# A change to a kernel

A Trainium2 kernel in raw Bass. Each change is traced through the code before it is run; then its result is given, and at the end why.

## The inputs

The reference program's inputs, by name, type and shape:

~~~text
x: float32 [32, 32, 128]
cond_1024: float32 [32, 128]
L0_cond_Wx: float32 [128, 128]
L0_cond_Wh: float32 [128, 128]
L0_cond_b: float32 [128]
L0_ffn_norm_scale: float32 [128]
L0_ffn_wg: float32 [128, 16]
L0_ffn_bg: float32 [16]
L0_ffn_w1: float32 [16, 128, 256]
L0_ffn_b1: float32 [16, 256]
L0_ffn_w2: float32 [16, 128, 128]
L0_ffn_b2: float32 [16, 128]
~~~

## The kernel

This version passes the check below. Parts that the changes do not touch are left out, as marked.

~~~python
import concourse.bass as bass
from concourse import mybir
from contextlib import ExitStack
def adaln_rnn_moe_kernel(nc, x, cond, wx, wh, b, norm_scale, wg, bg, w1, b1, w2, b2, out):
    F32 = mybir.dt.float32
    F32R = mybir.dt.float32r
    U32 = mybir.dt.uint32
    ALU = mybir.AluOpType
    ACT = mybir.ActivationFunctionType
    AX = mybir.AxisListType
    N, T, D = x.shape
    E, H, I2 = w1.shape
    P = 128
    W = 512
    K = 4
    LIMIT, EPS = 7.0, 1e-05
    TL = P // N
    NT = N * T // P
    NG = 4
    EG = E // NG
    NP = E // 2
    CHUNKS = [2, 2, 4]
    NC = len(CHUNKS)
    TILE0 = [sum(CHUNKS[:c]) for c in range(NC + 1)]
    EXPERTS = [W // (n * P) for n in CHUNKS]
    UNIT0 = [sum(E // r for r in EXPERTS[:c]) for c in range(NC + 1)]
    NU = UNIT0[NC]
    WARM, WARM_START, WARM_GAP = 512, 5, 256
    WARM_R, WARM_R_START = 128, 4
    LAG = 4
    POOL_LAG = 2
    ACT_DEPTH, SUM_DEPTH = 6, 5
    GROUP0 = list(range(CHUNKS[0])) + list(range(CHUNKS[0], NT + 1, 2))
    W1_AHEAD, W1_SHARED = 5, 3
    XW_TILES = W // P
    NQ = NT // 2
    PW = 2 * P
    STEP_SLOTS = 2
    W1_AT = 2
    HEAD = TL * CHUNKS[0]
    STATS = [None] + [(TL * 2 * (q + 1) - 1 - HEAD) // STEP_SLOTS + 1 for q in range(1, NQ)]
    RSTD = [None] + [v + 1 for v in STATS[1:]]
    GATES, GATES_T = [[k] + [v + 2 + k for v in STATS[1:]] for k in (0, 1)]
    ROWS_OUT = [UNIT0[c + 1] + LAG + 2 for c in range(NC - 1)] + [None]
    GATE_HALF = [2, 0, 1, 2]
    GATE_GROUPS = 4
    EQ = E // GATE_GROUPS
    ctx = ExitStack()
    with ctx:
        def sb(name, shape, dt=F32):
            return ctx.enter_context(nc.sbuf_tensor(name, shape, dt))
        def pb(name):
            return ctx.enter_context(nc.psum_tensor(name, [P, W], F32))
        def sem(name):
            return ctx.enter_context(nc.semaphore(name))
# ... lines 56 to 59 left out
        b1_sb = sb("b1_sb", [E, I2])
        wg_sb = sb("wg_sb", [H, E])
        bg_sb = sb("bg_sb", [P, E])
        b2_sb = sb("b2_sb", [E, H])
        w1_sb = sb("w1_sb", [H, E, I2])
        w2_sb = sb("w2_sb", [P, E, H])
        warm = sb("warm", [P, WARM], mybir.dt.bfloat16)
        warm_r = sb("warm_r", [P, WARM_R], F32R)
        ident = sb("ident", [P, P])
        zeros = sb("zeros", [P, P])
        ones = sb("ones", [P, 1])
        neg_half = sb("neg_half", [P, 1])
        euler = sb("euler", [P, 2, K - 1])
        limit_col = sb("limit_col", [P, 1])
# ... lines 74 to 83 left out
        xn = sb("xn", [H, NT * P])
        xn_hi = sb("xn_hi", [H, NT * P], F32R)
# ... lines 86 to 101 left out
        gate_rows = nc.dram_tensor("gate_rows", [NQ, E, PW], F32)
# ... lines 103 to 108 left out
        psA = [pb("psA0"), pb("psA1")]
        psB = [pb("psB0"), pb("psB1")]
        psX, psY, psR, psM = pb("psX"), pb("psY"), pb("psR"), pb("psM")
        rows_loaded = sem("rows_loaded")
        x0_loaded = sem("x0_loaded")
        x1_loaded = sem("x1_loaded")
        x_loaded = sem("x_loaded")
        wx_loaded = sem("wx_loaded")
        wh_loaded = sem("wh_loaded")
        b1_loaded = sem("b1_loaded")
        wg_loaded = sem("wg_loaded")
        bg_loaded = sem("bg_loaded")
        b2_loaded = sem("b2_loaded")
        w1_loaded = [sem(f"w1_loaded{g}") for g in range(NG)]
        w2_loaded = [sem(f"w2_loaded{g}") for g in range(NG)]
        warm_ready = sem("warm_ready")
        ident_ready = sem("ident_ready")
        consts_ready = sem("consts_ready")
        x_t = sem("x_t")
        xT_ready = sem("xT_ready")
        wg_ready = sem("wg_ready")
        w1_ready = sem("w1_ready")
        w1_half_ready = sem("w1_half_ready")
        w1_hi_ready = sem("w1_hi_ready")
        m_mm = sem("m_mm")
        raw_mm = sem("raw_mm")
        raw_read = sem("raw_read")
        m_read = sem("m_read")
        step_mm = sem("step_mm")
        step_done = sem("step_done")
# ... lines 139 to 141 left out
        xn_hi_ready = sem("xn_hi_ready")
        xn_ready = sem("xn_ready")
# ... lines 144 to 149 left out
        x_mm = sem("x_mm")
        x_read = sem("x_read")
        a_mm = sem("a_mm")
        b_mm = sem("b_mm")
# ... lines 154 to 157 left out
        lin_done = sem("lin_done")
        act_done = sem("act_done")
# ... lines 160 to 172 left out
        def cols(c):
            return slice(TILE0[c] * P, TILE0[c + 1] * P)
        def tiles(c):
            return slice(TILE0[c], TILE0[c + 1])
        def group_tiles(g):
            return range(GROUP0[g], GROUP0[g + 1])
        def group_cols(g, at=0):
            return slice(at + GROUP0[g] * P, at + GROUP0[g + 1] * P)
        def last_group(c):
            return GROUP0.index(TILE0[c + 1]) - 1
        def pair_tiles(q):
            return range(2 * q, 2 * q + 2)
        def pair_group(q):
            return GROUP0.index(2 * q + 2) - 1
        def first_pair(c):
            return TILE0[c] // 2
        def unit(u):
            c = max(k for k in range(NC) if UNIT0[k] <= u)
            return c, (u - UNIT0[c]) * EXPERTS[c], EXPERTS[c]
        def part(c, k):
            return slice(k * CHUNKS[c] * P, (k + 1) * CHUNKS[c] * P)
        def width(u):
            c, e0, r = unit(u)
            return r * CHUNKS[c] * P
        def pieces(u):
            h = W // 2
            return [slice(0, h), slice(h, W)] if u == NU - 1 else [slice(0, width(u))]
        def y_end_bank(k):
            return psM if k else psR
        def gate_block(u, o):
            c, e0, r = unit(u)
            k = GATE_HALF[first_pair(c)]
            if r > 1:
                return gate_cols[:, k, e0:e0 + r, :]
            return gate_cols[:, k + o.start // PW:k + o.stop // PW, e0, :]
        def by_pair(t):
            return t.rearrange("p (r n) -> p r n", n=PW)
        def gates_here(eng, u):
            c, e0, r = unit(u)
            for q in range(first_pair(c), first_pair(c + 1)):
                for k in range(e0 // EQ, (e0 + r - 1) // EQ + 1):
                    eng.wait_ge(cols_loaded[q][k], 16)
        def w1_low_count(p, a):
            return p + 1 if p < W1_SHARED else 2 * p - W1_SHARED + a + 1
        def steps_at(u, slot):
            t = HEAD + STEP_SLOTS * u + slot
            return [t] if slot < STEP_SLOTS and t < T else []
        def step_psum(t):
            if t < TL:
                return psY[:, t * N:(t + 1) * N]
            k = t % (TL * XW_TILES)
            return psR[:, k * N:(k + 1) * N]
        def at(table, v):
            return [k for k, w in enumerate(table) if w is not None and w == v]
        def psM_turn(what):
            order = ["rows", "b1"] + [(k, g) for g in range(last_group(0) + 1) for k in ("stats", "rstd")]
            later = []
            for q in range(1, NQ):
                g = pair_group(q)
                later += [(STATS[q], 1, ("stats", g)), (RSTD[q], 2, ("rstd", g))]
            order += [k[2] for k in sorted(later, key=lambda k: k[:2])]
            return order.index(what) + 1
        def psX_turn(what):
            later = [(GATES_T[q], 1, ("gates", q)) for q in range(NQ)]
            later += [(ROWS_OUT[c], 2, ("out", c)) for c in range(NC - 1)]
            order = ["x"] + [k[2] for k in sorted(later, key=lambda k: k[:2])]
            return order.index(what) + 1
        def store_end(eng, k, s):
            ts = slice(NT - 4 + 2 * k, NT - 2 + 2 * k)
            eng.dma_start(out_v[s][:, ts, :], y_sb[s * N:(s + 1) * N, ts, :]).then_inc(stored, 16)
        @block.sync
        def _(sp):
            sp.dma_start(rows[0:N, :], cond).then_inc(rows_loaded, 16)
            sp.dma_start(x_sb[:, 0:TL, :], x[:, 0:TL, :]).then_inc(x0_loaded, 16)
            sp.dma_start(wx_sb[:, :], wx).then_inc(wx_loaded, 16)
            sp.dma_start(wh_sb[:, :], wh).then_inc(wh_loaded, 16)
            sp.dma_start(x_sb[:, TL:4 * TL, :], x[:, TL:4 * TL, :]).then_inc(x1_loaded, 16)
            sp.dma_start(wg_sb[:, :], wg).then_inc(wg_loaded, 16)
            for g in range(NG):
                ge = slice(g * EG, (g + 1) * EG)
                sp.dma_start(w1_sb[:, ge, :], w1_v[:, ge, :]).then_inc(w1_loaded[g], 16)
                if g == 0:
                    sp.dma_start(b1_sb[:, :], b1).then_inc(b1_loaded, 16)
                    sp.dma_start(x_sb[:, 4 * TL:T, :], x[:, 4 * TL:T, :]).then_inc(x_loaded, 16)
                if g == 1:
                    sp.dma_start(bg_sb[:, :], bg.partition_broadcast(P)).then_inc(bg_loaded, 16)
# ... lines 259 to 262 left out
            def spread_gates(q):
                qc = slice(q * PW, (q + 1) * PW)
                sp.wait_ge(x_read, psX_turn(("gates", q)))
                sp.dma_start(gate_rows[q, :, :], gT[:, qc]).then_inc(rows_written, 16)
                sp.wait_ge(rows_written, 16 * (q + 1))
                if GATE_HALF[q] in GATE_HALF[:q]:
                    sp.wait_ge(actg_done, UNIT0[1])
                for k in range(GATE_GROUPS):
                    es = slice(k * EQ, (k + 1) * EQ)
                    sp.dma_start(gate_cols[:, GATE_HALF[q], es, :],
                                 gate_rows[q, es, :].partition_broadcast(P)).then_inc(cols_loaded[q][k], 16)
            def store_rows(c):
                for s in range(TL):
                    sp.dma_start(out_v[s][:, tiles(c), :], y_sb[s * N:(s + 1) * N, tiles(c), :]).then_inc(stored, 16)
# ... lines 277 to 287 left out
            for s in range(TL // 2, TL):
                store_end(sp, 1, s)
            sp.wait_ge(stored, 16 * TL * (NC + 1))
        @block.gpsimd
        def _(pool):
            chain = [0]
            def link(ins):
                chain[0] += 1
                ins.then_inc(pool_chain, 1)
                pool.wait_ge(pool_chain, chain[0])
            link(nc.gpsimd.memset(zeros[:, :], 0.0))
            nc.gpsimd.affine_select(out=ident[:, :], in_=zeros[:, :], compare_op=ALU.not_equal, fill=1.0, base=0,
# ... lines 300 to 305 left out
            nc.gpsimd.iota(iota_e[:, :], pattern=[[1, E]], base=0, channel_multiplier=0,
                           allow_small_or_imprecise_dtypes=True).then_inc(consts_ready, 1)
            pool.wait_ge(consts_ready, 1)
            def power_rstd(g):
                ts = group_tiles(g)
                pool.wait_ge(m_read, psM_turn(("stats", g)))
                nc.gpsimd.tensor_tensor(rstd[:, ts.start:ts.stop], meansq[:, ts.start:ts.stop],
                                        neg_half[:, :].to_broadcast([P, len(ts)]), ALU.pow).then_inc(rstd_ready, 1)
            def power_expo(q):
                tq = slice(2 * q, 2 * q + 2)
                pool.wait_ge(top_ready, q + 1)
                chain[0] += 1
                nc.gpsimd.tensor_tensor(expo[:, tq, 1:K], euler[:, :, :], diff[:, tq, 1:K],
                                        ALU.pow).then_inc(pool_chain, 1)
            def place_expo(q):
                pool.wait_ge(pool_chain, chain[0])
                pool.wait_ge(index_ready, q + 1)
                tq = slice(2 * q, 2 * q + 2)
                nc.gpsimd.tensor_tensor(hot[:, tq, :, :], hot[:, tq, :, :],
                                        expo[:, tq, :].rearrange("p j (o k) -> p j o k", o=1)
                                        .to_broadcast([P, 2, E, K]), ALU.mult).then_inc(hot_ready, 1)
            def xn_low(g):
                pool.wait_ge(xn_hi_ready, g - CHUNKS[0] + 1)
                nc.gpsimd.tensor_tensor(xn_lo[:, group_cols(g)], xn[:, group_cols(g)],
                                        xn_hi[:, group_cols(g)].bitcast(F32), ALU.subtract).then_inc(xn_ready, 1)
            def w1_low(p, a):
                pool.wait_ge(w1_hi_ready, 2 * p + a + 1)
                pe_ = slice(2 * p, 2 * p + 2)
                nc.gpsimd.tensor_tensor(w1_lo[:, pe_, a, :], w1_sb[:, pe_, a::2], w1_hi[:, pe_, a, :].bitcast(F32),
                                        ALU.subtract).then_inc(w1_half_ready, 1)
            def add_residuals(q):
                qc = slice(q * PW, (q + 1) * PW)
                pool.wait_ge(step_done, 2 * TL * (q + 1))
                pool.wait_ge(x_read, psX_turn("x"))
                nc.gpsimd.tensor_tensor(xT[:, qc], xT[:, qc], hT[:, N + q * PW:N + (q + 1) * PW],
                                        ALU.add).then_inc(xh_ready, 1)
            def gate_product(u):
                pool.wait_ge(act_done, u + 1)
                gates_here(pool, u)
                if u >= SUM_DEPTH:
                    pool.wait_ge(y_mm, u - SUM_DEPTH + 1)
                w = slice(0, width(u))
                nc.gpsimd.tensor_tensor(by_pair(actg[:, u % SUM_DEPTH, w]), by_pair(act[:, u % ACT_DEPTH, w]),
                                        gate_block(u, w), ALU.mult).then_inc(actg_done, 1)
# ... lines 350 to 372 left out
        def _(acte):
# ... lines 374 to 376 left out
            nc.scalar.activation(act[:, 0, 0:1], zeros[:, 0:1], ACT.Gelu_apprx_sigmoid)
            def tanh(t):
                acte.wait_ge(step_mm, t + 1)
                nc.scalar.activation(hT[:, (t + 1) * N:(t + 2) * N], step_psum(t), ACT.Tanh,
                                     bias=b_col[:, 0:1]).then_inc(step_done, 1)
            def w1_high(k):
                p, a = k // 2, k % 2
                pe_ = slice(2 * p, 2 * p + 2)
                acte.wait_ge(w1_loaded[2 * p // EG], 16)
                nc.scalar.activation(w1_hi[:, pe_, a, :], w1_sb[:, pe_, a::2], ACT.Copy).then_inc(w1_hi_ready, 1)
            def square(g):
                acte.wait_ge(step_done, TL * GROUP0[g + 1])
                nc.scalar.activation(sq[:, group_cols(g)], hT[:, group_cols(g, N)], ACT.Square).then_inc(sq_ready, 1)
            def copy_gates(q):
                m = psX_turn(("gates", q))
                acte.wait_ge(x_mm, m)
                nc.scalar.activation(gT[:, q * PW:(q + 1) * PW], psX[0:E, 0:PW], ACT.Copy).then_inc(x_read, 1)
            def copy_rows(c):
                m = psX_turn(("out", c))
                acte.wait_ge(x_mm, m)
                nc.scalar.activation(y_sb[:, tiles(c), :].rearrange("p j d -> p (j d)"), psX[:, 0:CHUNKS[c] * P],
                                     ACT.Copy).then_inc(x_read, 1)
# ... lines 399 to 410 left out
            for u in range(NU):
                for c in at(ROWS_OUT, u - 1):
                    copy_rows(c)
                c, e0, r = unit(u)
                if u == 0:
                    acte.wait_ge(m_read, psM_turn("b1"))
                acte.wait_ge(a_mm, u + 1)
                for k in range(r):
                    if k == 1:
                        for t in steps_at(u, 0):
                            tanh(t)
                    o = part(c, k)
                    last = nc.scalar.activation(psA[u % 2][:, o], psA[u % 2][:, o], ACT.Relu, scale=-1.0,
                                                bias=lim_b1a[:, e0 + k:e0 + k + 1])
                last.then_inc(relu_done, 1)
                acte.wait_ge(relu_done, u + 1)
                w = width(u)
                nc.scalar.activation(psA[u % 2][:, 0:w], psA[u % 2][:, 0:w], ACT.Gelu_apprx_sigmoid, scale=-1.0,
                                     bias=limit_col[:, :]).then_inc(swish_done, 1)
                for t in steps_at(u, 1):
                    tanh(t)
                for q in at(GATES_T, u):
                    copy_gates(q)
                for q in at(STATS, u + 1):
                    square(pair_group(q))
                if u + W1_AHEAD < NP:
                    w1_high(2 * (u + W1_AHEAD))
# ... lines 438 to 441 left out
            acte.wait_ge(out_mm, 2)
            nc.scalar.activation(y_sb[:, NT - 2, :], psA[1][:, 0:P], ACT.Copy).then_inc(rows_ready, 1)
            acte.wait_ge(rows_ready, 2)
            acte.wait_ge(last_rows, 1)
# ... lines 446 to 448 left out
        def _(dve):
            chain = [0]
            def link(ins):
                chain[0] += 1
                ins.then_inc(dve_chain, 1)
                dve.wait_ge(dve_chain, chain[0])
            def stats(g):
                ts = group_tiles(g)
                n = len(ts)
                dve.wait_ge(m_mm, psM_turn(("stats", g)))
                mean = nc.vector.tensor_scalar(meansq[:, ts.start:ts.stop], psM[:, 0:n], 1.0 / H, EPS, ALU.mult,
                                               ALU.add)
                if g < CHUNKS[0]:
                    mean.then_inc(m_read, 1)
                else:
                    copy_raw(ts, psM).then_inc(m_read, 1)
            def copy_raw(ts, bank):
                return nc.vector.tensor_copy(raw[:, ts.start:ts.stop, :], bank[:, 16:16 + len(ts) * E]
                                             .rearrange("p (j e) -> p j e", e=E))
            def normalise(g):
                m = psM_turn(("rstd", g))
                dve.wait_ge(m_mm, m)
                nc.vector.scalar_tensor_tensor(xn[:, group_cols(g)], hT[:, group_cols(g, N)], b_col[:, 1:2],
                                               psM[:, 0:len(group_tiles(g)) * P], ALU.mult, ALU.mult).then_inc(m_read, 1)
                dve.wait_ge(m_read, m)
                hi = nc.vector.tensor_copy(xn_hi[:, group_cols(g)], xn[:, group_cols(g)])
                if g >= CHUNKS[0]:
                    hi.then_inc(xn_hi_ready, 1)
                    return
                link(hi)
                nc.vector.tensor_tensor(xn_lo[:, group_cols(g)], xn[:, group_cols(g)],
                                        xn_hi[:, group_cols(g)].bitcast(F32), ALU.subtract).then_inc(xn_ready, 1)
            def mark(ins):
                chain[0] += 1
                ins.then_inc(dve_chain, 1)
            def settled():
                dve.wait_ge(dve_chain, chain[0])
            def route_logits(q):
                dve.wait_ge(rstd_ready, pair_group(q) + 1)
                for j in pair_tiles(q):
                    last = nc.vector.scalar_tensor_tensor(logits[:, j, :], raw[:, j, :], rstd[:, j:j + 1], bg_sb[:, :],
                                                          ALU.mult, ALU.add)
                mark(last)
            def route_top(q):
                settled()
                for j in pair_tiles(q):
                    last = nc.vector.max(top[:, j, :], logits[:, j, :])
                mark(last)
            def route_index(q):
                settled()
                ts = slice(2 * q, 2 * q + 2)
                nc.vector.tensor_tensor(diff[:, ts, :], top[:, ts, 0:K], top[:, ts, 0:1].to_broadcast([P, 2, K]),
                                        ALU.subtract).then_inc(top_ready, 1)
                for j in pair_tiles(q):
                    last = nc.vector.max_index(top_i[:, j, :], top[:, j, :], logits[:, j, :])
                mark(last)
            def route_float(q):
                settled()
                mark(nc.vector.tensor_copy(top_f[:, 2 * q:2 * q + 2, :], top_i[:, 2 * q:2 * q + 2, 0:K]))
            def route_hot(q):
                settled()
                ts = slice(2 * q, 2 * q + 2)
                nc.vector.tensor_tensor(
                    hot[:, ts, :, :],
                    iota_e[:, :].rearrange("p (a e o) -> p a e o", a=1, o=1).to_broadcast([P, 2, E, K]),
                    top_f[:, ts, :].rearrange("p j (o k) -> p j o k", o=1).to_broadcast([P, 2, E, K]),
                    ALU.is_equal).then_inc(index_ready, 1)
            def gates_sum(q):
                dve.wait_ge(hot_ready, q + 1)
                ts = slice(2 * q, 2 * q + 2)
                nc.vector.tensor_reduce(gate_sum[:, ts, :], hot[:, ts, :, :], AX.X, ALU.add)
                mark(nc.vector.tensor_reduce(den[:, ts], expo[:, ts, :], AX.X, ALU.add))
            def gates_inverse(q):
                settled()
                mark(nc.vector.reciprocal(inv[:, 2 * q:2 * q + 2], den[:, 2 * q:2 * q + 2]))
            def gates_scale(q):
                settled()
                ts = slice(2 * q, 2 * q + 2)
                nc.vector.tensor_tensor(
                    gates[:, ts, :], gate_sum[:, ts, :],
                    inv[:, ts].rearrange("p (j o) -> p j o", o=1).to_broadcast([P, 2, E]),
                    ALU.mult).then_inc(scale_done, 1)
            def close_gates(q):
                gates_sum(q)
                gates_inverse(q)
                gates_scale(q)
            def w1_low(p):
                pe_ = slice(2 * p, 2 * p + 2)
                dve.wait_ge(w1_hi_ready, 2 * p + 1)
                nc.vector.tensor_tensor(w1_lo[:, pe_, 0, :], w1_sb[:, pe_, 0::2], w1_hi[:, pe_, 0, :].bitcast(F32),
                                        ALU.subtract).then_inc(w1_ready, 1)
            def add_h(c):
                dve.wait_ge(y_mm, UNIT0[c + 1])
                dve.wait_ge(xh_ready, first_pair(c + 1))
                nc.vector.tensor_tensor(yT[:, cols(c)], xT[:, cols(c)], psY[:, 0:CHUNKS[c] * P],
                                        ALU.add).then_inc(yT_ready, 1)
            nc.vector.memset(warm[:, :], 0.0).then_inc(warm_ready, 1)
            nc.vector.memset(warm_r[:, :].bitcast(F32), 0.0).then_inc(warm_ready, 1)
            dve.wait_ge(m_mm, psM_turn("rows"))
            nc.vector.tensor_copy(hT[:, 0:N], psM[:, 0:N])
            nc.vector.tensor_copy(b_col[:, :], psM[:, N:N + 2]).then_inc(m_read, 1)
            dve.wait_ge(x_t, 1)
            nc.vector.tensor_copy(xT[:, 0:P], psB[0][:, 0:P]).then_inc(xT_ready, 1)
            dve.wait_ge(x_t, 2)
            nc.vector.tensor_copy(xT[:, P:2 * P], psB[0][:, P:2 * P]).then_inc(xT_ready, 1)
            dve.wait_ge(m_read, psM_turn("rows"))
            dve.wait_ge(wg_loaded, 16)
            nc.vector.tensor_scalar(wg_scaled[:, :], wg_sb[:, :], b_col[:, 1:2], None, ALU.mult).then_inc(wg_ready, 1)
            dve.wait_ge(m_mm, psM_turn("b1"))
            nc.vector.tensor_scalar(lim_b1a[:, :], psM[:, 0:E], -1.0, LIMIT, ALU.mult, ALU.add)
            nc.vector.tensor_scalar(one_b1b[:, :], psM[:, E:2 * E], 1.0, None, ALU.add).then_inc(m_read, 1)
            stats(0)
            dve.wait_ge(x_t, 3)
            nc.vector.tensor_copy(xT[:, 2 * P:4 * P], psB[1][:, 0:2 * P]).then_inc(xT_ready, 1)
            w1_low(0)
            normalise(0)
            stats(1)
            dve.wait_ge(raw_mm, 1)
            copy_raw(pair_tiles(0), psB[0]).then_inc(raw_read, 1)
            normalise(1)
            dve.wait_ge(consts_ready, 1)
            dve.wait_ge(bg_loaded, 16)
            route_logits(0)
            route_top(0)
            route_index(0)
            route_float(0)
            route_hot(0)
            w1_low(1)
            for v in range(NU):
                for c in range(NC - 1):
                    if v == UNIT0[c + 1] + LAG:
                        add_h(c)
                for q in at(RSTD, v - 1):
                    normalise(pair_group(q))
                if v < NU:
                    c, e0, r = unit(v)
                    dve.wait_ge(b_mm, v + 1)
                    for k in range(r):
                        o = part(c, k)
                        last = nc.vector.tensor_scalar(lin[:, v % 2, o], psB[v % 2][:, o],
                                                       one_b1b[:, e0 + k:e0 + k + 1], LIMIT + 1.0, ALU.add, ALU.min)
                    last.then_inc(lin_done, 1)
                for q in at(STATS, v):
                    stats(pair_group(q))
                if v:
                    for q in at(GATES, v):
                        close_gates(q)
                if v < NU:
                    dve.wait_ge(lin_done, v + 1)
                    dve.wait_ge(swish_done, v + 1)
                    if v >= ACT_DEPTH:
                        dve.wait_ge(actg_done, v - ACT_DEPTH + 1)
                    w = width(v)
                    nc.vector.scalar_tensor_tensor(act[:, v % ACT_DEPTH, 0:w], lin[:, v % 2, 0:w], 1.0 - LIMIT,
                                                   psA[v % 2][:, 0:w], ALU.max, ALU.mult).then_inc(act_done, 1)
                if v == 0:
                    dve.wait_ge(x_mm, psX_turn("x"))
                    nc.vector.tensor_copy(xT[:, 4 * P:NT * P], psX[:, 0:(NT - 4) * P]).then_inc(x_read, 1)
                    w1_low(2)
                    close_gates(0)
                for q in at(RSTD, v):
                    route_logits(q)
                    route_top(q)
                    route_index(q)
                    route_float(q)
                    route_hot(q)
            u = NU - 1
            dve.wait_ge(act_done, NU)
            gates_here(dve, u)
            dve.wait_ge(y_mm, u - SUM_DEPTH + 1)
# ... lines 619 to 627 left out
            dve.wait_ge(out_mm, 3)
            nc.vector.tensor_copy(y_sb[:, NT - 1, :], psB[0][:, 0:P]).then_inc(last_rows, 1)
        @block.tensor
        def _(pe):
            def turn(what):
                if psM_turn(what) > 1:
                    pe.wait_ge(m_read, psM_turn(what) - 1)
            def transpose_x(j, bank, k):
                for s in range(TL):
                    o = k * P + s * N
                    last = nc.tensor.transpose(bank[:, o:o + N], x_sb[:, j * TL + s, :], ident[0:N, 0:N])
                return last
            def x_wx(j, n):
                if j < XW_TILES:
                    pe.wait_ge(xT_ready, 1 if j == 0 else 2 if j == 1 else 3)
                else:
                    pe.wait_ge(x_read, psX_turn("x"))
                k = j % XW_TILES
                bank = psY if j == 0 else psR
                nc.tensor.matmul(bank[:, k * P:(k + n) * P], wx_sb[:, :], xT[:, j * P:(j + n) * P], start=True,
                                 stop=True, skip_group_check=True)
            def step(t):
                if t:
                    pe.wait_ge(step_done, t)
                if t == XW_TILES * TL:
                    x_wx(XW_TILES, NT - XW_TILES)
                nc.tensor.matmul(step_psum(t), wh_sb[:, :], hT[:, t * N:(t + 1) * N], start=False, stop=True,
                                 skip_group_check=True).then_inc(step_mm, 1)
            def sums(g):
                pe.wait_ge(sq_ready, g + 1)
                turn(("stats", g))
                for k, j in enumerate(group_tiles(g)):
                    last = nc.tensor.matmul(psM[:, k:k + 1], sq[:, j * P:(j + 1) * P], ones[:, :], start=True, stop=True)
                return last
            def raw_logits(ts, bank):
                for k, j in enumerate(ts):
                    last = nc.tensor.matmul(bank[:, 16 + k * E:16 + (k + 1) * E], hT[:, N + j * P:N + (j + 1) * P],
                                            wg_scaled[:, :], start=True, stop=True)
                return last
            def lay_rstd(g):
                pe.wait_ge(rstd_ready, g + 1)
                turn(("rstd", g))
                for k, j in enumerate(group_tiles(g)):
                    last = nc.tensor.transpose(psM[:, k * P:(k + 1) * P], rstd[:, j:j + 1].to_broadcast([P, P]),
                                               ident[:, :])
                last.then_inc(m_mm, 1)
            def keep_warm(n, w=WARM_GAP):
                for _ in range(n):
                    nc.tensor.matmul(psA[1][:, 0:w], warm[:, 0:P], warm[:, 0:w], start=True, stop=True)
            def turn_x(what):
                if psX_turn(what) > 1:
                    pe.wait_ge(x_read, psX_turn(what) - 1)
            def transpose_gates(q):
                pe.wait_ge(scale_done, q + 1)
                turn_x(("gates", q))
                for k, j in enumerate(pair_tiles(q)):
                    last = nc.tensor.transpose(psX[0:E, k * P:(k + 1) * P], gates[:, j, :], ident[:, :])
                last.then_inc(x_mm, 1)
            def up(u, a, bank, done):
                c, e0, r = unit(u)
                for k in range(r):
                    o = bank[:, part(c, k)]
                    for m, (w, x_part) in enumerate(((w1_hi, xn_hi), (w1_lo, xn_hi), (w1_hi, xn_lo))):
                        last = nc.tensor.matmul(o, w[:, e0 + k, a, :], x_part[:, cols(c)], start=(m == 0), stop=(m == 2))
                last.then_inc(done, 1)
            def y_parts(c):
                if c < NC - 1:
                    return [(slice(0, CHUNKS[c] * P), psY[:, 0:CHUNKS[c] * P])]
                return [(slice(k * PW, (k + 1) * PW), y_end_bank(k)[:, 0:PW]) for k in range(2)]
            def down(u):
                c, e0, r = unit(u)
                n = CHUNKS[c] * P
                if u == UNIT0[c]:
                    if c == 0:
                        pe.wait_ge(b2_loaded, 16)
                    elif c < NC - 1:
                        pe.wait_ge(yT_ready, c)
                    else:
                        pe.wait_ge(m_read, psM_turn(("rstd", pair_group(NQ - 1))))
                    pe.wait_ge(x_read, psX_turn(("gates", first_pair(c + 1) - 1)))
                    for o, y in y_parts(c):
                        nc.tensor.matmul(y, b2_sb[:, :], gT[:, cols(c)][:, o], start=True, stop=False)
                pe.wait_ge(actg_done, u + 1)
                if c == 0:
                    pe.wait_ge(w2_loaded[(e0 + r - 1) // EG], 16)
                for k in range(r):
                    for o, y in y_parts(c):
                        a = part(c, k) if r > 1 else o
                        last = nc.tensor.matmul(y, w2_sb[:, e0 + k, :], actg[:, u % SUM_DEPTH, a],
                                                start=False, stop=(e0 + k == E - 1))
                last.then_inc(y_mm, 1)
            def down_half(u, k):
                c, e0, r = unit(u)
                o = slice(k * PW, (k + 1) * PW)
                if u < NU - 1:
                    pe.wait_ge(actg_done, u + 1)
                else:
                    pe.wait_ge(actg_tail, k + 1)
                ins = nc.tensor.matmul(y_end_bank(k)[:, 0:PW], w2_sb[:, e0, :], actg[:, u % SUM_DEPTH, o],
                                       start=False, stop=(u == NU - 1))
                if u == NU - 1:
                    ins.then_inc(y_end, 1)
            def rows_end(k):
                pe.wait_ge(yT_ready, NC + k)
                for i in range(2):
                    j = NT - 4 + 2 * k + i
                    bank = psB[0] if k + i == 2 else psA[k]
                    last = nc.tensor.transpose(bank[:, (1 - k) * i * P:(1 - k) * i * P + P], yT[:, j * P:(j + 1) * P],
                                               ident[:, :])
                    if k or i:
                        last.then_inc(out_mm, 1)
            def transpose_out(c):
                pe.wait_ge(yT_ready, c + 1)
                turn_x(("out", c))
                for k in range(CHUNKS[c]):
                    j = TILE0[c] + k
                    last = nc.tensor.transpose(psX[:, k * P:(k + 1) * P], yT[:, j * P:(j + 1) * P], ident[:, :])
                last.then_inc(x_mm, 1)
            pe.wait_ge(warm_ready, 1)
            keep_warm(WARM_START, WARM)
            pe.wait_ge(warm_ready, 2)
            for _ in range(WARM_R_START):
                nc.tensor.matmul(psA[1][:, 0:WARM_R], warm_r[:, 0:P], warm_r[:, :], start=True, stop=True)
            pe.wait_ge(ident_ready, 1)
            pe.wait_ge(rows_loaded, 48)
            nc.tensor.transpose(psM[:, 0:N + 2], rows[:, :], ident[0:N + 2, 0:N + 2]).then_inc(m_mm, 1)
            pe.wait_ge(x0_loaded, 16)
            transpose_x(0, psB[0], 0).then_inc(x_t, 1)
            keep_warm(1)
            pe.wait_ge(wx_loaded, 16)
            pe.wait_ge(wh_loaded, 16)
            pe.wait_ge(m_read, psM_turn("rows"))
            x_wx(0, 1)
            for t in range(HEAD):
                step(t)
                if t == 0:
                    keep_warm(3)
                elif t == 1:
                    pe.wait_ge(x1_loaded, 16)
                    transpose_x(1, psB[0], 1).then_inc(x_t, 1)
                elif t == 2:
                    transpose_x(2, psB[1], 0)
                    keep_warm(1)
                elif t == 3:
                    x_wx(1, 1)
                    keep_warm(1)
                elif t == TL:
                    pe.wait_ge(b1_loaded, 16)
                    turn("b1")
                    for a in range(2):
                        last = nc.tensor.transpose(psM[:, a * E:(a + 1) * E], b1_sb[:, a::2], ident[0:E, 0:E])
                    last.then_inc(m_mm, 1)
                    keep_warm(2)
                elif t == TL + 1:
                    pe.wait_ge(consts_ready, 1)
                    sums(0).then_inc(m_mm, 1)
                    keep_warm(2)
                elif t == TL + 2:
                    transpose_x(3, psB[1], 1).then_inc(x_t, 1)
                    keep_warm(1)
                else:
                    lay_rstd(0)
                    keep_warm(2)
            sums(1).then_inc(m_mm, 1)
            pe.wait_ge(wg_ready, 1)
            raw_logits(pair_tiles(0), psB[0]).then_inc(raw_mm, 1)
            pe.wait_ge(x_loaded, 16)
            transpose_x(4, psX, 0)
            lay_rstd(1)
            x_wx(2, XW_TILES - 2)
            transpose_x(5, psX, 1)
            for v in range(NU):
                if v < NU:
                    c, e0, r = unit(v)
                    if c == 0:
                        pe.wait_ge(w1_ready if v < W1_SHARED else w1_half_ready, w1_low_count(v, 0))
                    if v == UNIT0[c]:
                        pe.wait_ge(xn_ready, last_group(c) + 1)
                    if v >= 2:
                        pe.wait_ge(act_done, v - 1)
                    up(v, 0, psA[v % 2], a_mm)
                    for t in steps_at(v, 0):
                        step(t)
                    for q in at(GATES_T, v):
                        transpose_gates(q)
                    if v == 0:
                        transpose_x(6, psX, 2)
                        transpose_x(7, psX, 3).then_inc(x_mm, 1)
                    for q in at(STATS, v):
                        sums(pair_group(q))
                        raw_logits(pair_tiles(q), psM).then_inc(m_mm, 1)
                    if v >= 2:
                        pe.wait_ge(lin_done, v - 1)
                    if v == 0:
                        pe.wait_ge(raw_read, 1)
                    if c == 0:
                        pe.wait_ge(w1_half_ready, w1_low_count(v, 1))
                    up(v, 1, psB[v % 2], b_mm)
                for t in steps_at(v, 1):
                    step(t)
                if v >= LAG:
                    down(v - LAG)
                for q in at(RSTD, v):
                    lay_rstd(pair_group(q))
                for c in at(ROWS_OUT, v):
                    transpose_out(c)
            rest = range(NU - LAG, NU)
            for u in rest:
                down_half(u, 0)
# ... lines 837 to 841 left out
_INS = ["x", "cond_1024", "L0_cond_Wx", "L0_cond_Wh", "L0_cond_b", "L0_ffn_norm_scale", "L0_ffn_wg", "L0_ffn_bg",
        "L0_ffn_w1", "L0_ffn_b1", "L0_ffn_w2", "L0_ffn_b2"]
def kernel(**inputs):
# ... lines 845 to 850 left out
    for name in _INS:
        a = _np.ascontiguousarray(inputs[name])
        arrays[f"in_{name}"] = a
        args.append(nc.dram_tensor(f"in_{name}", a.shape, _mybir.dt.from_np(a.dtype), kind="ExternalInput").ap())
    out = nc.dram_tensor("out", inputs["x"].shape, _mybir.dt.float32, kind="ExternalOutput").ap()
# ... lines 856 to 859 left out
~~~

## The check

Each version is built for the chip and then run in the instruction-level simulator with its race detector on. The run must end, and the outputs must be finite and agree with the reference within bounds. A version can fail by a data race, a semaphore race, a deadlock, NaN or inf, wrong values, a read of memory that it has not written, or a refusal by the build. The simulator fills memory that was never written with NaN and refuses most reads of bytes that still belong to an earlier tile. The race detector takes semaphore waits and drains, with what follows from them, as order. Queue order serves between TensorE's matmuls and transposes, except in the row-tile case below; on another engine it does not order a compute instruction's write after an earlier compute instruction's read, whatever the distance. It also counts as data races, when nothing orders them, two engines on one PSUM bank and 32-partition quadrant, reads included; two matmuls from different row tiles of one tiling mode into one bank and quadrant; and two Pool instructions in which different Q7 cores both read or both write the same 16 partitions, the cores being counted from each operand's start partition. A wait on an engine's compute instruction covers its earlier compute instructions. Most reads of SBUF or PSUM bytes last written under another tensor's name are refused, padding included.

## Change 1, to the kernel above

~~~diff
--- before.py
+++ after.py
@@ -25,8 +25,7 @@
     EXPERTS = [W // (n * P) for n in CHUNKS]
     UNIT0 = [sum(E // r for r in EXPERTS[:c]) for c in range(NC + 1)]
     NU = UNIT0[NC]
-    WARM, WARM_START, WARM_GAP = 512, 5, 256
-    WARM_R, WARM_R_START = 128, 4
+    WARM, WARM_START, WARM_GAP = 512, 7, 256
     LAG = 4
     POOL_LAG = 2
     ACT_DEPTH, SUM_DEPTH = 6, 5
@@ -63,8 +62,7 @@
         b2_sb = sb("b2_sb", [E, H])
         w1_sb = sb("w1_sb", [H, E, I2])
         w2_sb = sb("w2_sb", [P, E, H])
-        warm = sb("warm", [P, WARM], mybir.dt.bfloat16)
-        warm_r = sb("warm_r", [P, WARM_R], F32R)
+        warm = nc.const_aps.tensor(1.0, [P, WARM], mybir.dt.bfloat16)
         ident = sb("ident", [P, P])
         zeros = sb("zeros", [P, P])
         ones = sb("ones", [P, 1])
@@ -121,7 +119,6 @@
         b2_loaded = sem("b2_loaded")
         w1_loaded = [sem(f"w1_loaded{g}") for g in range(NG)]
         w2_loaded = [sem(f"w2_loaded{g}") for g in range(NG)]
-        warm_ready = sem("warm_ready")
         ident_ready = sem("ident_ready")
         consts_ready = sem("consts_ready")
         x_t = sem("x_t")
@@ -217,11 +214,11 @@
         def steps_at(u, slot):
             t = HEAD + STEP_SLOTS * u + slot
             return [t] if slot < STEP_SLOTS and t < T else []
+        def xw_bank(j):
+            return psY if j in (0, 2) else psR
         def step_psum(t):
-            if t < TL:
-                return psY[:, t * N:(t + 1) * N]
             k = t % (TL * XW_TILES)
-            return psR[:, k * N:(k + 1) * N]
+            return xw_bank(t // TL)[:, k * N:(k + 1) * N]
         def at(table, v):
             return [k for k, w in enumerate(table) if w is not None and w == v]
         def psM_turn(what):
@@ -235,7 +232,8 @@
         def psX_turn(what):
             later = [(GATES_T[q], 1, ("gates", q)) for q in range(NQ)]
             later += [(ROWS_OUT[c], 2, ("out", c)) for c in range(NC - 1)]
-            order = ["x"] + [k[2] for k in sorted(later, key=lambda k: k[:2])]
+            order = [k[2] for k in sorted(later, key=lambda k: k[:2])]
+            order.insert(1, "x")
             return order.index(what) + 1
         def store_end(eng, k, s):
             ts = slice(NT - 4 + 2 * k, NT - 2 + 2 * k)
@@ -325,7 +323,7 @@
                                         expo[:, tq, :].rearrange("p j (o k) -> p j o k", o=1)
                                         .to_broadcast([P, 2, E, K]), ALU.mult).then_inc(hot_ready, 1)
             def xn_low(g):
-                pool.wait_ge(xn_hi_ready, g - CHUNKS[0] + 1)
+                pool.wait_ge(xn_hi_ready, g + 1)
                 nc.gpsimd.tensor_tensor(xn_lo[:, group_cols(g)], xn[:, group_cols(g)],
                                         xn_hi[:, group_cols(g)].bitcast(F32), ALU.subtract).then_inc(xn_ready, 1)
             def w1_low(p, a):
@@ -416,13 +414,16 @@
                     acte.wait_ge(m_read, psM_turn("b1"))
                 acte.wait_ge(a_mm, u + 1)
                 for k in range(r):
-                    if k == 1:
+                    if k == 1 and u < LAG:
                         for t in steps_at(u, 0):
                             tanh(t)
                     o = part(c, k)
                     last = nc.scalar.activation(psA[u % 2][:, o], psA[u % 2][:, o], ACT.Relu, scale=-1.0,
                                                 bias=lim_b1a[:, e0 + k:e0 + k + 1])
                 last.then_inc(relu_done, 1)
+                if u >= LAG:
+                    for t in steps_at(u, 0):
+                        tanh(t)
                 acte.wait_ge(relu_done, u + 1)
                 w = width(u)
                 nc.scalar.activation(psA[u % 2][:, 0:w], psA[u % 2][:, 0:w], ACT.Gelu_apprx_sigmoid, scale=-1.0,
@@ -471,11 +472,10 @@
                 nc.vector.scalar_tensor_tensor(xn[:, group_cols(g)], hT[:, group_cols(g, N)], b_col[:, 1:2],
                                                psM[:, 0:len(group_tiles(g)) * P], ALU.mult, ALU.mult).then_inc(m_read, 1)
                 dve.wait_ge(m_read, m)
-                hi = nc.vector.tensor_copy(xn_hi[:, group_cols(g)], xn[:, group_cols(g)])
+                nc.vector.tensor_copy(xn_hi[:, group_cols(g)], xn[:, group_cols(g)]).then_inc(xn_hi_ready, 1)
                 if g >= CHUNKS[0]:
-                    hi.then_inc(xn_hi_ready, 1)
                     return
-                link(hi)
+                dve.wait_ge(xn_hi_ready, g + 1)
                 nc.vector.tensor_tensor(xn_lo[:, group_cols(g)], xn[:, group_cols(g)],
                                         xn_hi[:, group_cols(g)].bitcast(F32), ALU.subtract).then_inc(xn_ready, 1)
             def mark(ins):
@@ -542,8 +542,6 @@
                 dve.wait_ge(xh_ready, first_pair(c + 1))
                 nc.vector.tensor_tensor(yT[:, cols(c)], xT[:, cols(c)], psY[:, 0:CHUNKS[c] * P],
                                         ALU.add).then_inc(yT_ready, 1)
-            nc.vector.memset(warm[:, :], 0.0).then_inc(warm_ready, 1)
-            nc.vector.memset(warm_r[:, :].bitcast(F32), 0.0).then_inc(warm_ready, 1)
             dve.wait_ge(m_mm, psM_turn("rows"))
             nc.vector.tensor_copy(hT[:, 0:N], psM[:, 0:N])
             nc.vector.tensor_copy(b_col[:, :], psM[:, N:N + 2]).then_inc(m_read, 1)
@@ -558,9 +556,9 @@
             nc.vector.tensor_scalar(lim_b1a[:, :], psM[:, 0:E], -1.0, LIMIT, ALU.mult, ALU.add)
             nc.vector.tensor_scalar(one_b1b[:, :], psM[:, E:2 * E], 1.0, None, ALU.add).then_inc(m_read, 1)
             stats(0)
+            w1_low(0)
             dve.wait_ge(x_t, 3)
             nc.vector.tensor_copy(xT[:, 2 * P:4 * P], psB[1][:, 0:2 * P]).then_inc(xT_ready, 1)
-            w1_low(0)
             normalise(0)
             stats(1)
             dve.wait_ge(raw_mm, 1)
@@ -574,6 +572,8 @@
             route_float(0)
             route_hot(0)
             w1_low(1)
+            w1_low(2)
+            close_gates(0)
             for v in range(NU):
                 for c in range(NC - 1):
                     if v == UNIT0[c + 1] + LAG:
@@ -601,11 +601,9 @@
                     w = width(v)
                     nc.vector.scalar_tensor_tensor(act[:, v % ACT_DEPTH, 0:w], lin[:, v % 2, 0:w], 1.0 - LIMIT,
                                                    psA[v % 2][:, 0:w], ALU.max, ALU.mult).then_inc(act_done, 1)
-                if v == 0:
+                if v == 2:
                     dve.wait_ge(x_mm, psX_turn("x"))
                     nc.vector.tensor_copy(xT[:, 4 * P:NT * P], psX[:, 0:(NT - 4) * P]).then_inc(x_read, 1)
-                    w1_low(2)
-                    close_gates(0)
                 for q in at(RSTD, v):
                     route_logits(q)
                     route_top(q)
@@ -643,7 +641,7 @@
                 else:
                     pe.wait_ge(x_read, psX_turn("x"))
                 k = j % XW_TILES
-                bank = psY if j == 0 else psR
+                bank = xw_bank(j)
                 nc.tensor.matmul(bank[:, k * P:(k + n) * P], wx_sb[:, :], xT[:, j * P:(j + n) * P], start=True,
                                  stop=True, skip_group_check=True)
             def step(t):
@@ -688,6 +686,8 @@
                 for k in range(r):
                     o = bank[:, part(c, k)]
                     for m, (w, x_part) in enumerate(((w1_hi, xn_hi), (w1_lo, xn_hi), (w1_hi, xn_lo))):
+                        if m == 2 and k == 0 and a == 0 and u == UNIT0[c]:
+                            pe.wait_ge(xn_ready, last_group(c) + 1)
                         last = nc.tensor.matmul(o, w[:, e0 + k, a, :], x_part[:, cols(c)], start=(m == 0), stop=(m == 2))
                 last.then_inc(done, 1)
             def y_parts(c):
@@ -743,11 +743,7 @@
                     j = TILE0[c] + k
                     last = nc.tensor.transpose(psX[:, k * P:(k + 1) * P], yT[:, j * P:(j + 1) * P], ident[:, :])
                 last.then_inc(x_mm, 1)
-            pe.wait_ge(warm_ready, 1)
             keep_warm(WARM_START, WARM)
-            pe.wait_ge(warm_ready, 2)
-            for _ in range(WARM_R_START):
-                nc.tensor.matmul(psA[1][:, 0:WARM_R], warm_r[:, 0:P], warm_r[:, :], start=True, stop=True)
             pe.wait_ge(ident_ready, 1)
             pe.wait_ge(rows_loaded, 48)
             nc.tensor.transpose(psM[:, 0:N + 2], rows[:, :], ident[0:N + 2, 0:N + 2]).then_inc(m_mm, 1)
@@ -761,72 +757,71 @@
             for t in range(HEAD):
                 step(t)
                 if t == 0:
-                    keep_warm(3)
+                    keep_warm(2)
                 elif t == 1:
                     pe.wait_ge(x1_loaded, 16)
                     transpose_x(1, psB[0], 1).then_inc(x_t, 1)
                 elif t == 2:
                     transpose_x(2, psB[1], 0)
-                    keep_warm(1)
                 elif t == 3:
                     x_wx(1, 1)
-                    keep_warm(1)
                 elif t == TL:
                     pe.wait_ge(b1_loaded, 16)
                     turn("b1")
                     for a in range(2):
                         last = nc.tensor.transpose(psM[:, a * E:(a + 1) * E], b1_sb[:, a::2], ident[0:E, 0:E])
                     last.then_inc(m_mm, 1)
-                    keep_warm(2)
                 elif t == TL + 1:
                     pe.wait_ge(consts_ready, 1)
                     sums(0).then_inc(m_mm, 1)
-                    keep_warm(2)
                 elif t == TL + 2:
                     transpose_x(3, psB[1], 1).then_inc(x_t, 1)
-                    keep_warm(1)
                 else:
                     lay_rstd(0)
-                    keep_warm(2)
+                    x_wx(2, 1)
             sums(1).then_inc(m_mm, 1)
             pe.wait_ge(wg_ready, 1)
             raw_logits(pair_tiles(0), psB[0]).then_inc(raw_mm, 1)
-            pe.wait_ge(x_loaded, 16)
-            transpose_x(4, psX, 0)
             lay_rstd(1)
-            x_wx(2, XW_TILES - 2)
-            transpose_x(5, psX, 1)
+            x_wx(3, 1)
+            keep_warm(1)
             for v in range(NU):
-                if v < NU:
-                    c, e0, r = unit(v)
-                    if c == 0:
-                        pe.wait_ge(w1_ready if v < W1_SHARED else w1_half_ready, w1_low_count(v, 0))
-                    if v == UNIT0[c]:
-                        pe.wait_ge(xn_ready, last_group(c) + 1)
-                    if v >= 2:
-                        pe.wait_ge(act_done, v - 1)
-                    up(v, 0, psA[v % 2], a_mm)
+                c, e0, r = unit(v)
+                if c == 0:
+                    pe.wait_ge(w1_ready if v < W1_SHARED else w1_half_ready, w1_low_count(v, 0))
+                if v == UNIT0[c]:
+                    pe.wait_ge(xn_hi_ready, last_group(c) + 1)
+                if v >= 2:
+                    pe.wait_ge(act_done, v - 1)
+                up(v, 0, psA[v % 2], a_mm)
+                if v < LAG:
                     for t in steps_at(v, 0):
                         step(t)
-                    for q in at(GATES_T, v):
-                        transpose_gates(q)
-                    if v == 0:
-                        transpose_x(6, psX, 2)
-                        transpose_x(7, psX, 3).then_inc(x_mm, 1)
-                    for q in at(STATS, v):
-                        sums(pair_group(q))
-                        raw_logits(pair_tiles(q), psM).then_inc(m_mm, 1)
-                    if v >= 2:
-                        pe.wait_ge(lin_done, v - 1)
-                    if v == 0:
-                        pe.wait_ge(raw_read, 1)
-                    if c == 0:
-                        pe.wait_ge(w1_half_ready, w1_low_count(v, 1))
-                    up(v, 1, psB[v % 2], b_mm)
+                if v >= 2:
+                    pe.wait_ge(lin_done, v - 1)
+                if v == 0:
+                    pe.wait_ge(raw_read, 1)
+                if c == 0:
+                    pe.wait_ge(w1_half_ready, w1_low_count(v, 1))
+                up(v, 1, psB[v % 2], b_mm)
+                if v >= LAG:
+                    for t in steps_at(v, 0):
+                        step(t)
+                for q in at(GATES_T, v):
+                    transpose_gates(q)
+                if v == 2:
+                    pe.wait_ge(x_loaded, 16)
+                    turn_x("x")
+                    for j in range(XW_TILES, NT):
+                        last = transpose_x(j, psX, j - XW_TILES)
+                    last.then_inc(x_mm, 1)
+                for q in at(STATS, v):
+                    sums(pair_group(q))
+                    raw_logits(pair_tiles(q), psM).then_inc(m_mm, 1)
+                if v >= LAG:
+                    down(v - LAG)
                 for t in steps_at(v, 1):
                     step(t)
-                if v >= LAG:
-                    down(v - LAG)
                 for q in at(RSTD, v):
                     lay_rstd(pair_group(q))
                 for c in at(ROWS_OUT, v):
~~~

### Trace

1. The hunks, in order.
 - Constants: `WARM_R` is dropped and `WARM_START` becomes 7.
 - `warm` becomes a constant AP. `warm_r`, `warm_ready` and two DVE memsets go.
 - `xw_bank`/`step_psum`: tiles 0 and 2 use psY, the others psR.
 - `psX_turn`: "x" moves to second place.
 - Pool `xn_low`: new `xn_hi_ready` threshold.
 - ACT: for `u >= LAG` the slot-0 tanh follows the Relu loop.
 - DVE `normalise`: every group increments `xn_hi_ready`.
 - DVE order: `w1_low(0)` is earlier, `w1_low(2)` and `close_gates(0)` come before the loop, and the psX copy is at v == 2.
 - PE: `x_wx` bank, `up` waits for `xn_ready` inside, head and main loop reordered, x tiles 4..7 transposed at v == 2.

2. Sizes. The branches for t = 0..3, TL, TL+1, TL+2, else fit HEAD = 8, so TL = 4 and N = 32. `TILE0` ends at 8, so NT = 8, T = 32, NQ = 4. GROUP0 = [0,1,2,4,6,8]. STATS = 4, 8, 12; RSTD = 5, 9, 13; GATES = 0, 6, 10, 14; GATES_T = 1, 7, 11, 15. Steps t = 8+2u and 9+2u run for u = 0..11.

3. Does anything write `warm` before PE reads it? It is no longer a kernel tensor. `nc.const_aps.tensor(1.0, ...)` names a builder-held constant, whose initialisation is not printed. As a read operand, dim 0 is P partitions and the free slices are 128 and up to 512 wide, bf16, which is legal for both matmul operands. The products go to psA[1], are finite, and are overwritten by `start=True` in `up(1, 0, ...)`. All waits on `warm_ready` go with its increments. The initialisation stays a small residual.

4. Does the psY/psR swap lose a partial sum? The Trainium skill's PSUM page says `first_mm` clears written-bits over the whole bank in the touched quadrants, so each start must fall when no group in that bank is unfinished.
 - psY: j=0 serves steps 0..3. `x_wx(2, 1)` comes at t = 7, after those, and writes columns 256:384. Steps 8..11 address k = 8..11, columns 256:384.
 - psR: j=1 starts at t = 3 for steps 4..7. `x_wx(3, 1)` comes after them; steps 12..15 use 384:512.
 - `x_wx(4, 4)` at t = 16 fills psR whole. Step 24 gives tile 6, psR, column 256.
 No start intrudes on a live group.

5. Do PE writes meet ACT reads in those banks? At t = 7, step(7) has waited `step_done` 7, covering psY readers 0..3. `x_wx(3, 1)` follows `sums(1)`, which waits `sq_ready` 2; `square(1)` waits `step_done` 8, so tanh(7) has left psR. `x_wx(4, 4)` follows `step_done` 16. The new use of psY also meets `down(0)` at v = 4, whose bias matmul starts the bank: step(12) at v = 2 already waited `step_done` 12, so tanh(11) has read psY. Closed.

6. psX. Sorted order begins gates0, x, gates1. PE v = 1 transposes gates 0 (`x_mm` 1), and ACT u = 1 copies (`x_read` 1). PE v = 2 does `turn_x("x")`, which needs 1, transposes tiles 4..7 (512 columns), and `x_mm` becomes 2. DVE v = 2 waits 2 and copies, giving `x_read` 2. PE v = 4 in step(16) needs 2; gates1 at v = 7 needs 2. Each increment of `x_read` is caused after the previous one, although two engines make them, so no wait can be met out of order. `spread_gates(0)` needs only 1, which is the gT copy it reads.

7. xT bytes: tiles 2 and 3 are written by the psB[1] copy (`xT_ready` 3), which `x_wx(2, 1)` and `x_wx(3, 1)` await. Pool `add_residuals(1)` overwrites them after `step_done` 16, later than both reads. Tiles 4..7 are overwritten after `step_done` 24 or 32, past `x_wx(4, 4)`.

8. `xn_hi_ready`: groups 0..4 now raise it to 1..5. PE waits `last_group(c) + 1` = 2, 3, 5; Pool group 2 waits 3. In `normalise(1)` DVE waits 2 before reading xn_hi. The third product in `up`, the first to read xn_lo, waits `xn_ready` at k = 0, a = 0 of each chunk's first unit; later products follow on PE. Pool's increments to `xn_ready` come after `xn_hi_ready` 3, hence after DVE's two. Removing `link(hi)` also removes its increment of `chain[0]`, so later `mark`/`settled` counts agree.

9. Head deadlock? `w1_low(0)` before the `x_t` 3 copy needs `w1_hi_ready` 1 from ACT; PE through step(7) waits on nothing after it except `x_wx(2, 1)`, at t = 7 after `lay_rstd(0)`. ACT's tanh(0..7) need only those steps. `stats(0)` precedes, so `rstd_ready` 1 and `m_read` 3 can come. No cycle in printed lines.

10. `close_gates(0)` before v = 0 needs `hot_ready` 1, fed by `route_hot(0)` and Pool's `place_expo(0)`. PE up to v = 1 needs no DVE loop result: at v = 0 and 1 it waits no `act_done` or `lin_done`. Pool's call order and ACT's early `w1_high` calls are left out. `add_residuals` now needs `x_read` 2, met at DVE v = 2; ahead of `place_expo(0)` it would block, but its first consumer is `add_h(0)`, four units past chunk 0. The printed lines show no such placement.

11. Middle trip, v = 4: PE up(4,0), up(4,1) with `lin_done` 3, step(16), `sums(2)` (square at u = 3, `step_done` 16), `down(0)`, step(17). ACT u = 4 does both Relus, tanh(16), Gelu, tanh(17). Up(4,1) needs nothing from ACT u = 4. `down(0)` needs `actg_done` 1 from unit 0, so its placement before step(17) depends only on older work in printed lines. DVE v = 4 waits `b_mm` 5, then `stats`, in PE's new order too. v = 7: gates1 needs `scale_done` 2, from DVE v = 6. Last step trip, u = 11: t = 30, 31, r = 2, and ACT still runs slot 0.

12. psB[0]: raw logits are read before `raw_read` 1, awaited before up(0,1). psB[1]'s x tiles are out before up(1,1), through `xT_ready` 3.

13. Weighing: no printed access is left unordered and no count disagrees. The riskiest new access is tile 2's start in psY, closed by `pe.wait_ge(step_done, t)` in `step`, with the same wait at step(12) guarding `down(0)`. The residual risk is Pool's unseen call order and the constant AP. The forecast is a pass.

Verdict before the run: it passes the check (chance of passing: 85 in 100).

### Result

The version passed the check. It also gave the right result on a Trainium2 chip.

## Why change 1 passed

A near version failed with a data race:

~~~text
PsumBankConflict: PSUM bank conflict (core 0): Activation READ(psR) and the earlier PE WRITE(psR) both use PSUM bank 6, partitions 0-31, and nothing orders them: the earlier instruction is PE instruction #42 and engine Activation is only synchronized with PE instructions through #40.
Prior Instruction I-1058 :  PE Matmult wait:S[xT_ready]>=3 out=[dt.float32@psR_set+256:[[512, 128], [1, 128]]] in=[dt.float32@xT_set+256:[[1024, 128], [1, 128]], dt.float32@wx_sb_set:[[128, 128], [1, 128]]] start_tensor_calc=True stop_tensor_calc=True tile_size=(128, 128) tile_position=(0, 0) 
[cut]
~~~

From that version to this one:

~~~diff
--- before.py
+++ after.py
@@ -215,9 +215,9 @@
             t = HEAD + STEP_SLOTS * u + slot
             return [t] if slot < STEP_SLOTS and t < T else []
+        def xw_bank(j):
+            return psY if j in (0, 2) else psR
         def step_psum(t):
-            if t < TL:
-                return psY[:, t * N:(t + 1) * N]
             k = t % (TL * XW_TILES)
-            return psR[:, k * N:(k + 1) * N]
+            return xw_bank(t // TL)[:, k * N:(k + 1) * N]
         def at(table, v):
             return [k for k, w in enumerate(table) if w is not None and w == v]
@@ -642,5 +642,5 @@
                     pe.wait_ge(x_read, psX_turn("x"))
                 k = j % XW_TILES
-                bank = psY if j == 0 else psR
+                bank = xw_bank(j)
                 nc.tensor.matmul(bank[:, k * P:(k + n) * P], wx_sb[:, :], xT[:, j * P:(j + n) * P], start=True,
                                  stop=True, skip_group_check=True)
~~~

The easiest place to break was the early projection of x tile 2, `x_wx(2, 1)`, issued at t = 7 behind `step(7)` and `lay_rstd(0)`. Steps 4 to 7 accumulate in psR, and `tanh(7)` may still be reading psR then.

With `return psY if j in (0, 2) else psR`, tile 2 goes to psY. Its last readers are tanh(0) to tanh(3), and `step(7)` has already passed `pe.wait_ge(step_done, t)` with t = 7. Tile 3 does use psR, but `x_wx(3, 1)` follows `sums(1)`, which waits for `sq_ready` 2; `square(1)` waits for `step_done` 8, so tanh(7) is finished.

The near version had `bank = psY if j == 0 else psR`. Its message shows a PE write at `psR_set+256`, waiting for `xT_ready` 3: tile 2's columns. The write is PE #42 and Activation is ordered only through #40. Since `lay_rstd(0)` is a single transpose, #40 is likely `step(7)` and the reader likely `tanh(7)`; the message's cut leaves the reader unnamed.

The deciding rule is the check's: two engines on one PSUM bank and quadrant must be ordered, even at different columns. The Trainium skill's PSUM page calls such a PE write beside a ScalarE read a collision that raises an error. The near version on a chip: not run.

The trace in hindsight. The forecast was right. Steps 4 and 5 decided it: tile 2 in columns 256:384 of psY, `step_done` 7 covering readers 0..3, and `step_done` 8 through `square(1)` before tile 3 enters psR. Step 13 names the same access as the riskiest, and the near message confirms that the bank choice matters. 

Steps 3, 9 and 10 left the constant's initialisation, the early `w1_high` calls and Pool's call order to unseen lines. The simulator pass settles these for the checker, and the chip run separately gave a right result.

To carry over. When a matmul into PSUM is moved earlier, find which bank the other engine's latest read still uses, and check that a wait covers that read even when the columns are disjoint.
